# Strided-patch embedding, two attention layers and two mixture-of-experts layers, forward pass

A Trainium2 kernel in raw Bass, and a series of changes to it. Each change is traced through the code, then its result is given.

The kernel embeds windows of 25 samples at stride 12 and takes 128 images, in 16 groups of 8, through ReLU attention, a mixture-of-experts layer, rotary softmax attention and a second mixture-of-experts layer. In the first stage SP loads groups into three `image` buffers, DVE's `part` rearranges them into `cols`, and PE sums 25 taps into `sum_bank` for units of 16 images. In the last stage DVE gathers a group's sum in `osb`, PE transposes it into the PSUM bank `back`, DVE adds `h` into `fin[g % 2]`, and SP stores that tile to `out`. Every stage gives each compute engine its own instruction stream, and named semaphores such as `parted`, `o_ready`, `o_turned`, `added` and `sent` order the engines against each other and against the DMAs.

## The inputs

The reference program's inputs, by name, type and shape:

~~~text
x: float32 [128, 1, 64, 1000]
L0_tok_weight: float32 [1600, 64]
L0_tok_bias: float32 [64]
L0_attn_Wq: float32 [64, 64]
L0_attn_Wk: float32 [64, 64]
L0_attn_Wv: float32 [64, 64]
L0_attn_Wo: float32 [64, 64]
L0_ffn_router_w1: float32 [64, 32]
L0_ffn_router_b1: float32 [32]
L0_ffn_router_w2: float32 [32, 6]
L0_ffn_router_b2: float32 [6]
L0_ffn_expert_w1: float32 [6, 64, 64]
L0_ffn_expert_b1: float32 [6, 64]
L0_ffn_expert_w2: float32 [6, 64, 64]
L0_ffn_expert_b2: float32 [6, 64]
L0_ffn_expert_w3: float32 [6, 64, 64]
L0_ffn_expert_b3: float32 [6, 64]
L1_attn_Wq_comp: float32 [64, 64]
L1_attn_Wkv_comp: float32 [64, 64]
L1_attn_Wqc: float32 [64, 48]
L1_attn_Wqr: float32 [64, 16]
L1_attn_Wkc: float32 [64, 48]
L1_attn_Wkr: float32 [64, 16]
L1_attn_Wv: float32 [64, 64]
L1_ffn_router_w: float32 [8, 64]
L1_ffn_w1: float32 [8, 64, 64]
L1_ffn_b1: float32 [8, 64]
L1_ffn_w2: float32 [8, 64, 64]
L1_ffn_b2: float32 [8, 64]
~~~

## The kernel

This version passes the check below. Parts that the changes do not touch are left out, as marked.

~~~python
from contextlib import ExitStack
import concourse.bass as bass
import numpy as np
from concourse import mybir
F32 = mybir.dt.float32
F32R = mybir.dt.float32r
BF16 = mybir.dt.bfloat16
ALU = mybir.AluOpType
ACT = mybir.ActivationFunctionType
AX_X = mybir.AxisListType.X
B = 128
R = 64
T = 1000
PW, SW = 25, 12
L = (T - PW) // SW + 1
D = 64
G = 8
NG = B // G
NPAIR = G // 2
HALF = NPAIR * L
E0, E1 = 6, 8
EP = 8
RH = 32
ROPE0 = 48
EPS = 1e-5
BIG = 1e30
CP = 32
NR = 3 * CP
UNIT = 16
NU = B // UNIT
NBLOCK = L + (PW - 1) // SW
MULTIPLY_IN, SCALE_IN = (2, 3), (4, 5)
RING = 3
AHEAD = 3
def constants():
    l = np.arange(L)
    count = np.maximum(l, 1).astype(np.float32)
    relu_mask = (l[:, None] <= l[None, :]).astype(np.float32) / count[None, :]
    causal_bias = np.where(l[None, :] <= l[:, None], 0.0, -BIG).astype(np.float32)
    half = (D - ROPE0) // 2
    theta = (np.float32(1.0) / np.power(np.float32(10000.0), np.arange(half, dtype=np.float32) / np.float32(half))).astype(np.float32)
    angle = (np.arange(L, dtype=np.float32)[:, None] * theta[None, :]).astype(np.float32)
    cos, sin = np.cos(angle).astype(np.float32), np.sin(angle).astype(np.float32)
    rope = np.zeros((2, 2, 2, D - ROPE0, L), np.float32)
    place = np.zeros((2, 2, 2, D - ROPE0, 2, D), np.float32)
    for r in range(D - ROPE0):
        rope[:, 0, :, r], rope[:, 1, :, r] = cos[:, r // 2], sin[:, r // 2]
        for s in (0, 1):
            place[:, 0, s, r, s, ROPE0 + r] = 1.0
            place[:, 1, s, r, s, ROPE0 + r + 1 - 2 * (r % 2)] = 1.0 - 2.0 * (r % 2)
    out = {
        "c_ident": np.eye(128, dtype=np.float32),
        "c_relu_mask": relu_mask,
        "c_causal_bias": causal_bias,
        "c_rope": rope.reshape(128, L),
        "c_place": place.reshape(128, 128),
    }
    for tag, E in (("0", E0), ("1", E1)):
        sel = np.zeros((2, 2, CP, E // 2, 2, D), np.float32)
        part = np.zeros((3, CP, 3), np.float32)
        for i in range(3):
            part[i, :, i] = 1.0
            for e in range(E):
                sel[0, 0, EP * i + e, e // 2, e % 2, :] = 1.0
                sel[1, 0, EP * i + e, e // 2, (e + (E == E0)) % 2, :] = 1.0
        out["c_sel" + tag] = sel.reshape(4 * CP, E // 2 * 2 * D)
        out["c_part" + tag] = part.reshape(NR, 3)
        out["c_first" + tag] = np.tile((E - np.arange(E)).astype(np.float32), (L, 1))
    return out
def in_groups(step, first=0):
    for g in range(first, NG):
        step(g)
def exists(g):
    return 0 <= g < NG
def wait(eng, sem, value):
    if value > 0:
        eng.wait_ge(sem, value)
def go(program, stops=-1):
    while stops and next(program, program) is not program:
        stops -= 1
class Chain:
    def __init__(self, eng, sem):
        self.eng, self.sem, self.k = eng, sem, 0
    def mark(self, ins):
        ins.then_inc(self.sem, 1)
        self.k += 1
    def settle(self):
        if self.k:
            self.eng.wait_ge(self.sem, self.k)
    def __call__(self, ins):
        self.mark(ins)
        self.settle()
class Tiles:
    pass
def slots(t, g):
    return t[:, g * G:g * G + G, :]
def slot(t, g, b):
    return t[:, g * G + b, :]
def column(t, g, b):
    return t[:, g * G + b:g * G + b + 1]
def build(nc, A, out):
    with ExitStack() as ctx:
        def sb(name, shape, dt=F32):
            return ctx.enter_context(nc.sbuf_tensor(name, shape, dt))
        psum = ctx.enter_context(nc.psum_tensor("bank", [128, 8, 512], F32))
# ... lines 106 to 114 left out
        def sem(name):
            return ctx.enter_context(nc.semaphore(name))
# ... lines 117 to 123 left out
        with ExitStack() as inner:
            P = stage_patches(nc, A, inner, sem, banks, h, stats, ident, ident16, attn, moe, norm[0])
        Z = zeroed_tiles(sb, sem)
        R = stage_relu_attention(nc, ctx, sem, psum, h, stats, ident, attn, norm[0], norm[1], Z, P)
        with ExitStack() as inner:
            M = stage_moe(nc, inner, sem, psum, h, stats, ident, ident16, 0, moe[0], norm[1], norm[2], Z, R, None, moe[1])
            S = stage_rope_attention(nc, inner, sem, psum, h, stats, ident, attn[1], norm[2], norm[3], Z, M)
        with ExitStack() as inner:
            N = stage_moe(nc, inner, sem, psum, h, stats, ident, ident16, 1, moe[1], norm[3], None, Z, S, out, None)
        S.behind = N
        with nc.Block() as block:
            @block.sync
            def _(sp):
                P.sync(sp)
                N.sync(sp)
            @block.gpsimd
            def _(pool):
                for stage in (P, R, M, S, N):
                    stage.gpsimd(pool)
# ... lines 143 to 234 left out
def zeroed_tiles(sb, sem):
    Z = Tiles()
# ... lines 237 to 243 left out
def stage_patches(nc, A, stack, new_sem, banks, h, stats, ident, ident16, attn, moe, following):
    def sb(name, shape, dt=F32):
        return stack.enter_context(nc.sbuf_tensor(name, shape, dt))
    def sem(name):
        return new_sem(name)
    x = A["x"].rearrange("(k s) o r t -> (s o r) k t", s=2)
    image = [sb(f"image{p}", [128, NPAIR, T]) for p in range(3)]
    cols = [sb(f"cols{p}", [128, SW, UNIT // 2, NBLOCK]) for p in (0, 1)]
    weight = sb("tok_weight", [128, PW, D])
    bias = sb("tok_bias", [128, 1])
    fm = [[sb(f"tok_fm{p}{s}", [128, HALF]) for s in (0, 1)] for p in (0, 1)]
    loaded = [[sem(f"image_loaded{p}{q}") for q in (0, 1)] for p in range(3)]
    weights, consts = sem("weights_loaded"), sem("consts_loaded")
    parted = sem("image_parted")
    summed = sem("patches_summed")
    activated = sem("patches_activated")
    turned = sem("patches_turned")
    stored = sem("patches_stored")
    own = sem("patches_own")
    sum_bank = [banks[0:2], banks[2:4]]
    turn_bank = banks[4:6]
    w = A["L0_tok_weight"].rearrange("(r c) d -> r c d", c=PW)
    b1 = A["L0_tok_bias"].rearrange("(d a) -> d a", a=1)
    def sync(sp):
        def load(g):
            for q in (0, 1):
                sp.dma_start(image[g % 3][:, 2 * q:2 * q + 2, :], x[:, NPAIR * g + 2 * q:NPAIR * g + 2 * q + 2, :]).then_inc(loaded[g % 3][q], 16)
        for g in range(3):
            load(g)
        def step(g):
            if exists(g + 3):
                sp.wait_ge(parted, 2 * g + 2)
                load(g + 3)
        in_groups(step)
        for W in moe:
            W.load(sp)
    def gpsimd(pool):
        for W in (*attn, *moe):
            W.clear(pool)
        for f in range(AHEAD):
            following.normalise(pool, f)
    def scalar(act):
        for s in (0, 1):
            act.dma_start(weight[s * R:(s + 1) * R, :, :], w).then_inc(weights, 16)
        for s in (0, 1):
            act.dma_start(bias[s * D:(s + 1) * D, :], b1).then_inc(consts, 16)
        act.dma_start(ident[:], A["c_ident"]).then_inc(consts, 16)
        act.wait_ge(consts, 3 * 16)
        for u in range(NU):
            act.wait_ge(summed, u + 1)
            if u >= 2:
                act.wait_ge(turned, u - 1)
            for s in (0, 1):
                act.activation(fm[u % 2][s][:], sum_bank[u % 2][s][:, 0:HALF], ACT.Gelu, bias=bias[:]).then_inc(activated, 1)
            if u == 0:
                for W in attn:
                    W.load(act)
            yield
    def tensor(pe):
        pe.wait_ge(weights, 2 * 16)
        def turn(u):
            if u == 0:
                pe.wait_ge(consts, 3 * 16)
            if u >= 1:
                pe.wait_ge(stored, u)
            for s in (0, 1):
                pe.wait_ge(activated, 2 * u + 1 + s)
                for j in range(NPAIR):
                    mm = pe.transpose(turn_bank[s][0:L, 128 * j:128 * j + 128], fm[u % 2][s][:, L * j:L * j + L], ident[:])
            mm.then_inc(turned, 1)
        def window(u, c, s, t, j0, j1):
            m = c // SW
            return pe.matmul(sum_bank[u % 2][s][t * D:(t + 1) * D, L * j0:L * j1], weight[s * R:(s + 1) * R, c, :],
                             cols[u % 2][s * R:(s + 1) * R, c % SW, 2 * j0 + t:2 * j1:2, m:m + L],
                             start=(c == 0), stop=(c == PW - 1))
        for u in range(NU):
            if u == 0:
                for j in (0, 2):
                    pe.wait_ge(parted, j + 2)
                    for c in range(PW):
                        for s in (0, 1):
                            for t in (0, 1):
                                mm = window(u, c, s, t, j, j + 2)
            else:
                pe.wait_ge(parted, 4 * u + 4)
                if u >= 2:
                    pe.wait_ge(activated, 2 * u - 2)
                for c in range(PW):
                    if u == NU - 1 and c == 9:
                        turn(u - 1)
                    if u == NU - 1 and c in (13, 18):
                        yield
                    for s in (0, 1):
                        for t in (0, 1):
                            mm = window(u, c, s, t, 0, NPAIR)
            mm.then_inc(summed, 1)
            if 1 <= u < NU - 1:
                turn(u - 1)
            if u in MULTIPLY_IN:
                k = MULTIPLY_IN.index(u)
                for i in (0, 1):
                    attn[i].multiply(pe, k, banks[6 + i])
            yield
        turn(NU - 1)
    def vector(dve):
        scale = following.scale(dve, 0)
        def part(g, q):
            u, k = g // 2, NPAIR * (g % 2) + 2 * q
            dve.wait_ge(loaded[g % 3][q], g // 3 * 16 + 16)
            if u >= 2:
                dve.wait_ge(summed, u - 1)
            src, dst = image[g % 3][:, 2 * q:2 * q + 2, :], cols[u % 2][:, :, k:k + 2, :]
            dve.tensor_copy(dst[:, :, :, 0:NBLOCK - 1], src[:, :, 0:(NBLOCK - 1) * SW].rearrange("p k (m c) -> p c k m", c=SW))
            dve.tensor_copy(dst[:, 0, :, NBLOCK - 1:NBLOCK], src[:, :, (NBLOCK - 1) * SW:(NBLOCK - 1) * SW + 1]).then_inc(parted, 1)
        def store(u):
            dve.wait_ge(turned, u + 1)
            for s in (0, 1):
                ins = dve.tensor_copy(h[:, UNIT * u + s:UNIT * u + UNIT:2, :], turn_bank[s][0:L, :].rearrange("p (b d) -> p b d", d=D))
            ins.then_inc(stored, 1)
        def statistics(g):
            dve.wait_ge(stored, g // 2 + 1)
            for b in range(G):
                ins = dve.bn_stats(slot(stats, g, b), slot(h, g, b))
            ins.then_inc(following.counted, 1)
        for i in range(4):
            part(i // 2, i % 2)
        dve.wait_ge(consts, 3 * 16)
        dve.tensor_copy(ident16[:], ident[:]).then_inc(own, 1)
        for u in range(NU):
            if u + 1 < NU:
# ... lines 374 to 392 left out
    P = Tiles()
# ... lines 394 to 396 left out
class LayerNorm:
# ... lines 398 to 407 left out
    def mark(self, ins):
        self.k += 1
        ins.then_inc(self.own, 1)
    def link(self, dve, ins):
        self.mark(ins)
        dve.wait_ge(self.own, self.k)
    def scale(self, dve, part):
# ... lines 415 to 439 left out
        self.link(dve, dve.scalar_tensor_tensor(q, q, -0.5 * 0.375 ** 3, var, ALU.mult, ALU.mult))
        dve.scalar_tensor_tensor(self.rstd[:, cols], q, 1.5 * 0.375, d, ALU.add, ALU.mult).then_inc(self.scaled, 1)
    def count(self, dve, g):
        for b in range(G):
            ins = dve.bn_stats(slot(self.stats, g, b), slot(self.h, g, b))
        ins.then_inc(self.counted, 1)
    def rows(self, g):
        return self.xn[g % 3][:].rearrange("p (b d) -> p b d", d=D)
    def normalise(self, pool, g):
        pool.wait_ge(self.scaled, 1 + sum(end <= g for end in self.ends))
        wait(pool, self.normed, g)
        mean, rstd = (t[:, G * g:G * g + G].unsqueeze(2) for t in (self.mean, self.rstd))
        pool.tensor_tensor(self.centred[:], slots(self.h, g), mean.broadcast_to([L, G, D]), ALU.subtract).then_inc(self.shifted, 1)
        pool.wait_ge(self.shifted, g + 1)
        if self.halves:
            pool.tensor_tensor(self.rows(g).rearrange("p (j s) d -> p s j d", s=2), self.centred[:].rearrange("p (s j) d -> p s j d", s=2),
                               self.rstd[:, G * g:G * g + G].rearrange("p (s j) -> p s j", s=2).unsqueeze(3).broadcast_to([L, 2, NPAIR, D]),
                               ALU.mult).then_inc(self.normed, 1)
        else:
            pool.tensor_tensor(self.rows(g), self.centred[:], rstd.broadcast_to([L, G, D]), ALU.mult).then_inc(self.normed, 1)
def relu_weights(nc, A, sb, sem, ident):
    W = Tiles()
# ... lines 462 to 467 left out
    def clear(pool):
        for t in (W.qk, W.vo):
            pool.memset(t[:], 0.0).then_inc(cleared, 1)
    def load(eng):
        for i, n in enumerate(("L0_attn_Wq", "L0_attn_Wk", "L0_attn_Wv", "L0_attn_Wo")):
            eng.dma_start(raw[:, i, :], A[n]).then_inc(loaded, 16)
        eng.dma_start(W.mask[:], A["c_relu_mask"]).then_inc(loaded, 16)
    def multiply(pe, k, bank):
        if k == 0:
            pe.wait_ge(loaded, 5 * 16)
            for s in (0, 1):
                pe.matmul(bank[s * D:(s + 1) * D, s * D:(s + 1) * D], raw[:, 0, :], raw[:, 1, :], start=True, stop=True)
            pe.transpose(bank[0:D, 3 * D:4 * D], raw[:, 3, :], ident[0:D, 0:D]).then_inc(in_bank, 1)
        else:
            pe.wait_ge(placed, 3)
            for s in (0, 1):
                mm = pe.matmul(bank[s * D:(s + 1) * D, s * D:(s + 1) * D], raw[:, 2, :], wo_t[:], start=True, stop=True)
            mm.then_inc(in_bank, 1)
    def place(dve, k, bank):
        dve.wait_ge(cleared, 2)
        dve.wait_ge(in_bank, k + 1)
        for s in (0, 1):
            block = slice(s * D, (s + 1) * D)
            dve.tensor_copy((W.vo if k else W.qk)[block, block], bank[block, block]).then_inc(placed, 1)
        if k == 0:
            dve.tensor_copy(wo_t[:], bank[0:D, 3 * D:4 * D]).then_inc(placed, 1)
    W.clear, W.load, W.multiply, W.put = clear, load, multiply, place
    W.placed, W.n_placed = placed, 5
    return W
def rope_weights(nc, A, sb, sem, ident):
    W = Tiles()
# ... lines 499 to 506 left out
    def clear(pool):
        pool.memset(W.w[:], 0.0).then_inc(cleared, 1)
    def load(eng):
        for i, n in enumerate(("L1_attn_Wq_comp", "L1_attn_Wkv_comp")):
            eng.dma_start(comp[:, i, :], A[n]).then_inc(loaded, 16)
        for i, n in enumerate(("L1_attn_Wqc", "L1_attn_Wkc")):
            eng.dma_start(heads[:, i, 0:ROPE0], A[n]).then_inc(loaded, 16)
        for i, n in enumerate(("L1_attn_Wqr", "L1_attn_Wkr")):
            eng.dma_start(heads[:, i, ROPE0:D], A[n]).then_inc(loaded, 16)
        eng.dma_start(heads[:, 2, :], A["L1_attn_Wv"]).then_inc(loaded, 16)
        eng.dma_start(W.rope[:], A["c_rope"]).then_inc(loaded, 16)
        eng.dma_start(W.place[:], A["c_place"]).then_inc(loaded, 16)
        eng.dma_start(W.bias[:], A["c_causal_bias"]).then_inc(loaded, 16)
    def multiply(pe, k, bank):
        if k == 0:
            pe.wait_ge(loaded, 10 * 16)
            for i in (0, 1):
                mm = pe.transpose(bank[0:D, D * i:D * i + D], comp[:, i, :], ident[0:D, 0:D])
            mm.then_inc(in_bank, 1)
        else:
# ... lines 527 to 530 left out
            mm.then_inc(in_bank, 1)
    def place(dve, k, bank):
        dve.wait_ge(in_bank, k + 1)
        if k == 0:
            dve.tensor_copy(comp_t[:], bank[0:D, 0:2 * D].rearrange("p (i d) -> p i d", d=D)).then_inc(placed, 1)
            return
        dve.wait_ge(cleared, 1)
        for s in (0, 1):
            rows, cols = slice(s * D, (s + 1) * D), slice(s * D, (s + 1) * D)
            for i in (0, 1):
                dve.tensor_copy(W.w[rows, i, s * D:s * D + ROPE0], bank[rows, D * i:D * i + ROPE0]).then_inc(placed, 1)
                for a in (0, 1):
                    at = D * i + (2 * a + s) * (D - ROPE0)
                    dve.tensor_copy(W.w[rows, 2, at:at + D - ROPE0], bank[rows, D * i + ROPE0:D * i + D]).then_inc(placed, 1)
            dve.tensor_copy(W.w[rows, 3, cols], bank[rows, 2 * D:3 * D]).then_inc(placed, 1)
    W.clear, W.load, W.multiply, W.put = clear, load, multiply, place
    W.placed, W.n_placed = placed, 15
    return W
def stage_relu_attention(nc, stack, new_sem, psum, h, stats, ident, weights, mine, following, Z, before):
    def sb(name, shape, dt=F32):
        return stack.enter_context(nc.sbuf_tensor(name, shape, dt))
    def sem(name):
        return new_sem("ra_" + name)
    xt = [sb(f"ra_xt{p}", [128, HALF]) for p in (0, 1)]
    q = [sb(f"ra_q{p}", [128, HALF]) for p in (0, 1)]
    W = weights[0]
# ... lines 557 to 570 left out
    def gpsimd(pool):
        pool.wait_ge(before.parted, 4 * NU)
        for t in (*v, *Z.ct, Z.cp, Z.rh):
            pool.memset(t[:], 0.0).then_inc(Z.pool_cleared, 1)
        pool.wait_ge(Z.pool_cleared, 8)
        pool.memset(Z.rh[2 * RH:2 * RH + 1, :], 1.0).then_inc(Z.pool_cleared, 1)
        pool.wait_ge(Z.pool_cleared, 9)
        def step(f):
            wait(pool, x_turned, f - 2)
            mine.normalise(pool, f)
        for f in range(AHEAD, NG):
            step(f)
            if f == NG - 2:
                pool.wait_ge(normed, NG - 1)
                following.normalise(pool, 0)
                pool.wait_ge(following.normed, 1)
        pool.wait_ge(normed, NG)
        for f in range(1, AHEAD):
            following.normalise(pool, f)
    def scalar(act):
        def copy_x(g):
            act.wait_ge(x_turned, g + 1)
            act.activation(xt[g % 2][:], x_bank[:, 0:HALF], ACT.Copy).then_inc(x_ready, 1)
        def copy_qv(g):
            act.wait_ge(q_done, g + 1)
            wait(act, scored, g - 1)
            act.activation(q[g % 2][:], q_bank[:, 0:HALF], ACT.Copy).then_inc(q_ready, 1)
            act.wait_ge(v_done, g + 1)
            wait(act, mixed, g - 2)
            if g == 0:
                act.wait_ge(Z.pool_cleared, 4)
            act.activation(v[g % 3][0:L, :], v_bank[0:L, :], ACT.Copy).then_inc(v_ready, 1)
        copy_x(0)
        copy_x(1)
        yield
        copy_qv(0)
        def step(g):
            if exists(g + 2):
                copy_x(g + 2)
            if exists(g + 1):
                copy_qv(g + 1)
        for g in range(NG):
            step(g)
            yield
# ... lines 615 to 634 left out
        def image(b):
            at = 128 * (b % NPAIR) + D * (b // NPAIR)
            return slice(at, at + D)
# ... lines 638 to 681 left out
        def add(g):
            dve.wait_ge(mixed, g + 1)
            dve.tensor_tensor(slots(h, g), o_bank[g % 2][0:L, :].rearrange("p (b d) -> p b d", d=D), slots(h, g), ALU.add).then_inc(added, 1)
        def statistics(g):
            dve.wait_ge(added, g + 1)
            for b in range(G):
                ins = dve.bn_stats(slot(stats, g, b), slot(h, g, b))
            ins.then_inc(following.counted, 1)
        def weigh(g):
            dve.wait_ge(scored, g + 1)
            wait(dve, mixed, g - 1)
            dve.scalar_tensor_tensor(
                pt[g % 2][0:L], s_bank, 0.0, W.mask[:].unsqueeze(1).broadcast_to([L, G, L]), ALU.max, ALU.mult).then_inc(weighed, 1)
# ... lines 695 to 710 left out
    R = Tiles()
# ... lines 712 to 714 left out
def stage_rope_attention(nc, stack, new_sem, psum, h, stats, ident, W, mine, following, Z, before):
    def sb(name, shape, dt=F32):
        return stack.enter_context(nc.sbuf_tensor(name, shape, dt))
    def sem(name):
        return new_sem("sa_" + name)
# ... lines 720 to 755 left out
    SCALE = float(D) ** -0.5
    S = Tiles()
    def gpsimd(pool):
        def step(f):
            wait(pool, x_turned, f - 2)
            mine.normalise(pool, f)
        in_groups(step, AHEAD)
        pool.wait_ge(normed, NG)
        for f in range(AHEAD):
            following.normalise(pool, f)
    def scalar(act):
        def copy_x(g):
            act.wait_ge(x_turned, g + 1)
            act.activation(xt[g % 2][:], xo_bank[:, 0:HALF], ACT.Copy).then_inc(x_ready, 1)
        def copy_qk(g):
            act.wait_ge(qk_done, g + 1)
            wait(act, scored, g - 1)
            act.activation(qk[g % 2][:], qk_bank, ACT.Copy).then_inc(qk_ready, 1)
        def copy_v(g):
            act.wait_ge(v_done, g + 1)
            wait(act, mixed, g - 3)
            act.activation(v[g % 4][0:L, :], rv_bank[0:L, :], ACT.Copy).then_inc(v_ready, 1)
        def copy_p(g):
            act.wait_ge(p_turned, g + 1)
            wait(act, mixed, g - 1)
            act.activation(pt[g % 2][0:L], p_bank.rearrange("p c (b l) -> p c b l", l=L), ACT.Copy).then_inc(p_ready, 1)
        def raise_(g):
            act.wait_ge(shifted, g + 1)
            wait(act, p_turned, g - 1)
            wait(act, shared, g - 1)
            for b in range(G):
                act.activation(prob[g % 2][:, b, :], masked[g % 2][:, b, :], ACT.Exp, bias=low[g % 2][:, b:b + 1], scale=SCALE,
                               accum_out=total[g % 2][:, b:b + 1]).then_inc(raised, 1)
        copy_x(0)
        copy_x(1)
        yield
        act.activation(unused[:], W.bias[:, 0:1], ACT.Exp)
        copy_qk(0)
        copy_v(0)
        copy_x(2)
        copy_qk(1)
        copy_v(1)
        for g in range(NG):
            if exists(g - 1) and g - 1 < NG - 2:
                copy_p(g - 1)
            if exists(g + 3):
                copy_x(g + 3)
            yield
            raise_(g)
            if exists(g + 2):
                copy_qk(g + 2)
                copy_v(g + 2)
            yield
        copy_p(NG - 1)
# ... lines 810 to 831 left out
        def project_v(g):
            pe.wait_ge(r_turned, g + 1)
            for j in range(NPAIR):
                mm = pe.matmul(rv_bank[0:L, 128 * j:128 * j + 128], xt[g % 2][:, L * j:L * j + L], w[:, 3, :], start=True, stop=True)
            mm.then_inc(v_done, 1)
# ... lines 837 to 853 left out
        def image(b):
            at = 128 * (b % NPAIR) + D * (b // NPAIR)
            return slice(at, at + D)
# ... lines 857 to 901 left out
    def vector(dve):
        def rope_parts(g):
            dve.wait_ge(r_done, g + 1)
            wait(dve, qk_done, g)
            dve.tensor_tensor(turned[:], rv_bank[:, 0:HALF].rearrange("p (j l) -> p j l", l=L),
                              rope[:].unsqueeze(1).broadcast_to([128, NPAIR, L]), ALU.mult).then_inc(r_turned, 1)
        def mask(g):
            dve.wait_ge(scored, g + 1)
            wait(dve, raised, G * g - G)
            dve.tensor_tensor(masked[g % 2][:], s_bank, bias[:].unsqueeze(1).broadcast_to([L, G, L]), ALU.add).then_inc(biased, 1)
            dve.wait_ge(biased, g + 1)
            dve.tensor_reduce(top[:], masked[g % 2][:], AX_X, ALU.max).then_inc(topped, 1)
            dve.wait_ge(topped, g + 1)
            dve.tensor_scalar(low[g % 2][:], top[:], -SCALE, None, ALU.mult).then_inc(shifted, 1)
        def add(g):
            dve.wait_ge(raised, G * g + G)
            dve.reciprocal(share[:], total[g % 2][:]).then_inc(shared, 1)
# ... lines 919 to 922 left out
            dve.wait_ge(scaled, g + 1)
            dve.tensor_tensor(slots(h, g), mixed_sb[:], slots(h, g), ALU.add).then_inc(added, 1)
        def copy_p(g):
            dve.wait_ge(p_turned, g + 1)
            wait(dve, mixed, g - 1)
            dve.tensor_copy(pt[g % 2][0:L], p_bank.rearrange("p c (b l) -> p c b l", l=L)).then_inc(p_ready, 1)
        def statistics(g):
            dve.wait_ge(added, g + 1)
            for b in range(G):
                ins = dve.bn_stats(slot(stats, g, b), slot(h, g, b))
            ins.then_inc(following.counted, 1)
# ... lines 934 to 965 left out
def moe_weights(nc, A, sb, sem, layer):
    last = layer == 1
    E = E1 if last else E0
    NP = E // 2
    tag = f"m{layer}_"
    W = Tiles()
    W.w1 = sb(tag + "w1", [128, E, D])
    W.b1 = sb(tag + "b1", [128, NP])
    S = 1 if last else 2
    RC = 2 * EP if last else 2 * RH
# ... lines 976 to 993 left out
    def clear(pool):
        for i, t in enumerate(zeroed):
            pool.memset(t[:], 0.0).then_inc(W.cleared, 1)
            pool.wait_ge(W.cleared, i + 1)
    def load(eng):
        def get(dst, src):
            W.n_loads += 1
            eng.dma_start(dst, src).then_inc(W.loaded, 16)
        w_in, b_in = A["L1_ffn_w1" if last else "L0_ffn_expert_w1"], A["L1_ffn_b1" if last else "L0_ffn_expert_b1"]
        w_out, b_out = A["L1_ffn_w2" if last else "L0_ffn_expert_w3"], A["L1_ffn_b2" if last else "L0_ffn_expert_b3"]
        eng.wait_ge(W.cleared, len(zeroed))
        with nc.allow_non_contiguous_dma(reason="small biases"):
            for s in (0, 1):
# ... lines 1007 to 1027 left out
    def prepare(dve):
        done = 0
        def link(ins):
            nonlocal done
            done += 1
            ins.then_inc(W.prepared, 1)
            dve.wait_ge(W.prepared, done)
        dve.wait_ge(W.loaded, W.n_loads * 16)
        link(dve.tensor_copy(W.sel[:], W.sel_raw[:]))
        yield
# ... lines 1038 to 1051 left out
def stage_moe(nc, stack, new_sem, psum, h, stats, ident, ident16, layer, W, mine, following, Z, before, out, later):
    last = layer == 1
    E = E1 if last else E0
    NP = E // 2
    LAST = NP - 1
    FRONT = 4
    if last:
        ROUTE = {(0, 0): (2,), (0, 2): (3,), (0, 3): (4,), (1, 0): (5,), (1, 1): (6,), (1, 2): (7, 0), (1, 3): (1,)}
        FIRST_ROUTE = {(0, 0): (0, 1), (0, 1): (2,), (0, 2): (3,), (0, 3): (4,)}
        COMBINE, SECOND = 3, (0, 1)
        SCALE_MINE, SCALE_NEXT = ({(0, 2): 3, (0, 3): 3}, {(1, 1): 1, (2, 3): 1, (3, 1): 1, (4, 3): 1, (5, 1): 1, (6, 3): 1}), ()
        COUNT, PREPARE = {}, ()
    else:
        ROUTE = {(0, 0): (0, 1), (0, 1): (2,), (0, 2): (3, 4), (1, 0): (5, 6), (1, 1): (7,)}
        FIRST_ROUTE = ROUTE
        COMBINE, SECOND = 2, (0, 1)
        SCALE_MINE = {(1, 0): 2, (1, 1): 1, (1, 2): 3}, {(3, 0): 2, (5, 0): 2, (7, 0): 2}
        SCALE_NEXT = {(11, 0): 2, (11, 2): 1, (13, 0): 2, (13, 2): 1}, {}
        PREPARE = ((5, 2), (7, 2), (9, 0), (9, 2))
        COUNT = {(0, LAST): NG - 1}
    def pair_of(g, r):
        return g // 2 + 2 if last and r < 2 and g % 2 else (g + 2) // 2 if g % 2 == 0 else (g + 1) // 2
    def sb(name, shape, dt=F32):
        return stack.enter_context(nc.sbuf_tensor(f"m{layer}_{name}", shape, dt))
    def sem(name):
        return new_sem(f"m{layer}_{name}")
# ... lines 1078 to 1099 left out
    def turn_bank(f):
        return psum[:, (0, 2, 3, 2, 0)[f], :] if last and f <= FRONT else front
# ... lines 1102 to 1113 left out
    h1_done, h1_ready = sem("h1_done"), sem("h1_ready")
    h2_done, h2_ready = sem("h2_done"), sem("h2_ready")
    cb_done = sem("cb_done")
    hm_ready = sem("hm_ready")
    o_pairs = sem("o_pairs")
    o_done = sem("o_done")
    o_even = sem("o_even")
    o_ready = sem("o_ready")
    o_turned = sem("o_turned")
    added = sem("added")
    chain = sem("chain")
    sent = [sem(f"sent{p}") for p in (0, 1)] if last else None
    def sync(sp):
        if last:
            dst = out.rearrange("b l d -> l b d")
            def step(g):
                sp.wait_ge(added, g + 1)
                sp.dma_start(dst[:, G * g:G * g + G, :], fin[g % 2][:]).then_inc(sent[g % 2], 16)
            in_groups(step)
            for p in (0, 1):
                sp.wait_ge(sent[p], NG // 2 * 16)
    def gpsimd(pool):
        def step(f):
            wait(pool, x_turned, f - 2)
            if last and f > FRONT + 1:
                pool.wait_ge(hm_ready, NP * (f - FRONT - 2) + 1)
            mine.normalise(pool, f)
        in_groups(step, AHEAD)
        if following is not None:
            pool.wait_ge(normed, NG)
            for f in range(AHEAD):
                following.normalise(pool, f)
    def scalar(act):
        def copy_x(f):
            act.wait_ge(x_turned, f + 1)
            if last:
                wait(act, o_ready, f - FRONT - 1)
            else:
                wait(act, h1_done, (f - FRONT - 1) * NP)
            act.activation(xt[f % len(xt)][:], turn_bank(f)[:, 0:HALF], ACT.Copy).then_inc(x_ready, 1)
        def router_hidden(f):
            if f == 0:
                act.wait_ge(Z.pool_cleared, 9)
            act.wait_ge(r_done, f + 1)
            wait(act, routed, f)
            act.activation(rh[0:2 * RH, :], front[0:2 * RH, 0:HALF], ACT.Relu, bias=W.br1[:]).then_inc(r_ready, 1)
        def exponents(n):
            act.wait_ge(lg_read, 2 * n + 2)
            act.activation(ev[:], lg[n % 2][:], ACT.Exp).then_inc(exp_a, 1)
# ... lines 1163 to 1168 left out
        def round_part(n, i):
            if i == 0:
                act.wait_ge(cw_ready, n + 1)
                act.wait_ge(c_turned, 2 * n)
            else:
                act.wait_ge(rest_ready, 2 * n + i)
            act.activation(cp[:, :, :, i * EP:i * EP + E], (cw if i == 0 else rest)[:].unsqueeze(2).broadcast_to([L, 2 * G, 3, E]),
                           ACT.Copy).then_inc(cp_ready if i == 2 else rounded, 1)
        def combine(g):
            act.wait_ge(c_turned, g + 1)
            wait(act, o_done, g - 1)
            act.activation(ct[g % 2][0:NR, :, :], back[0:NR, 0:G * L // 2].bitcast(BF16).rearrange("p (b l) -> p b l", l=L),
                           ACT.Copy).then_inc(c_ready, 1)
# ... lines 1182 to 1186 left out
        def hidden2(g, k):
# ... lines 1188 to 1192 left out
            ins.then_inc(h2_ready, 1)
        def output(g):
            act.wait_ge(o_done, g + 1)
            wait(act, o_turned, g)
            act.activation(osb[:], o_bank[:, 0:HALF], ACT.Copy).then_inc(o_ready, 1)
        act.wait_ge(prepared, W.n_prepared)
        if last:
# ... lines 1200 to 1236 left out
                            router_hidden(f)
                    if (g % 2, k) == (1, 2) and exists(f):
                        exponents((g + 3) // 2)
                if (g % 2, k) == SECOND and exists(g + 2):
                    weight_of_second(g // 2 + 1)
                if k == COMBINE and exists(g + 1):
                    combine(g + 1)
                if last:
                    if k == 0 and g and exists(f):
                        copy_x(f)
                    if g % 2 and k < 3 and exists(g + 1):
                        round_part((g + 1) // 2, k)
        if not last:
            yield
            output(NG - 1)
    def tensor(pe):
        def turn(f):
            pe.wait_ge(normed, f + 1)
            if last and f <= FRONT:
                if f in (0, FRONT):
                    pe.wait_ge(before.scaled, NG if f else NG - 4)
                elif f < 3:
                    pe.wait_ge(before.qk_ready, NG)
                else:
                    pe.wait_ge(x_ready, 2)
# ... lines 1262 to 1268 left out
        def router(f):
            pe.wait_ge(x_ready, f + 1)
            pe.matmul(front[0:2 * RH, 0:HALF], W.wr[:], xt[f % len(xt)][:], start=True, stop=True).then_inc(r_done, 1)
        def logits(f):
            pe.wait_ge(x_ready if last else r_ready, f + 1)
# ... lines 1274 to 1282 left out
        def turn_combine(g):
            pe.wait_ge(cp_ready, g // 2 + 1)
            if g >= 2:
                pe.wait_ge(added, g - 1)
            elif last:
                wait(pe, c_ready, g)
# ... lines 1289 to 1321 left out
        def sum_pair(g, k):
            pe.wait_ge(hm_ready, g * NP + k + 1)
            if k == 0:
                wait(pe, o_ready, g)
                if g == 0 and not last:
                    pe.wait_ge(before.added, NG)
            for s in (0, 1):
                cols = slice(s * D, (s + 1) * D)
# ... lines 1330 to 1336 left out
        def finish_sum(g):
            for s in (0, 1):
# ... lines 1339 to 1343 left out
                else:
                    mm = pe.matmul(o_bank[cols, 0:HALF], W.bo[0:NR, :], ct[g % 2][0:NR, s:G:2, :], start=False, stop=True)
            mm.then_inc(o_done, 1)
        def turn_output(g):
            pe.wait_ge(o_ready, g + 1)
            if not last and exists(g + 1 + FRONT):
                pe.wait_ge(lg_read, g + 2 + FRONT)
            else:
                pe.wait_ge(c_ready, min(g + 2, NG))
            if g == NG - 1:
                pe.wait_ge(added, g)
            for j in range(NPAIR):
                mm = pe.transpose(back[0:L, 128 * j:128 * j + 128], osb[:, L * j:L * j + L], ident[:])
            mm.then_inc(o_turned, 1)
        pe.wait_ge(prepared, W.n_prepared)
        if last:
            turn(0)
            yield
            turn(1)
            yield
            pe.wait_ge(before.v_ready, NG)
            logits(0)
            yield
            turn(2)
            logits(1)
# ... lines 1369 to 1377 left out
        else:
# ... lines 1379 to 1386 left out
            yield
        def pair_before(g, k, step):
            if k:
                step(g, k - 1)
            elif exists(g - 1):
                step(g - 1, LAST)
        def step0(g):
            f = g + FRONT
            for k in range(NP):
# ... lines 1396 to 1400 left out
                if (g, k) == (0, 0):
                    pe.wait_ge(before.added, NG - 1)
                layer2(g, k)
                if (g, k) == (NG - 1, LAST):
# ... lines 1405 to 1455 left out
    def vector(dve):
        ch = Chain(dve, chain)
        def wide(t, n=2 * G):
            return t.unsqueeze(2).broadcast_to([L, n, E])
        firsts = W.first[:].unsqueeze(1).broadcast_to([L, 2 * G, E])
        def take_logits(f):
# ... lines 1462 to 1464 left out
            if last:
                dve.tensor_copy(here, bank).then_inc(lg_read, 1)
                return
            ch(dve.tensor_reduce(top[:, f % 2, :], bank, AX_X, ALU.max))
            dve.tensor_tensor(here, bank, wide(top[:, f % 2, :], G), ALU.subtract).then_inc(lg_read, 1)
        def split(n, i):
            at = slice(i * EP, i * EP + E)
# ... lines 1472 to 1489 left out
        def route_last(n, r):
# ... lines 1491 to 1512 left out
            if r == 5:
# ... lines 1514 to 1517 left out
                ch(dve.tensor_tensor(s2[:], s2[:], wide(small[:, 7, :]), ALU.mult))
                dve.tensor_tensor(cw[:], s1[:], s2[:], ALU.add).then_inc(cw_ready, 1)
                dve.wait_ge(cw_ready, n + 1)
            if r >= 6:
                split(n, r - 6)
        def route(n, k):
# ... lines 1524 to 1532 left out
            if k == 1:
                ch.mark(dve.reciprocal(small[:, 6, :], small[:, 5, :]))
                ch(dve.scalar_tensor_tensor(rest[:], s1[:], -4.0, ev[:], ALU.mult, ALU.add))
                ch(dve.tensor_reduce(second, rest[:], AX_X, ALU.max))
                dve.scalar_tensor_tensor(small[:, 3, :], second, -1.0, small[:, 6, :], ALU.add, ALU.mult).then_inc(exp_in, 1)
                ch.mark(dve.tensor_tensor(idx[:], rest[:], wide(second), ALU.subtract))
            if k == 2:
# ... lines 1540 to 1553 left out
        def weigh(g, k):
            n = g * NP + k
            dve.wait_ge(cb_done, n + 1)
            dve.wait_ge(h1_ready if last else h2_ready, n + 1)
            wait(dve, o_pairs, n + 1 - NP)
            src = h1 if last else h2
            dve.tensor_tensor(hm[k][:], cb_bank, src[n % RING][:], ALU.mult).then_inc(hm_ready, 1)
        def output(g):
            dve.wait_ge(o_done, g + 1)
            wait(dve, o_turned, g)
            dve.tensor_tensor(osb[:], o_banks[0], xt[g % len(xt)][:], ALU.add).then_inc(o_even, 1)
            dve.wait_ge(o_even, g + 1)
            dve.tensor_tensor(osb[:], o_banks[1], osb[:], ALU.add).then_inc(o_ready, 1)
        def residual(g):
            dve.wait_ge(o_turned, g + 1)
            if last and g >= 2:
                dve.wait_ge(sent[g % 2], g // 2 * 16)
            dst = fin[g % 2][:] if last else slots(h, g)
            dve.tensor_tensor(dst, back[0:L, :].rearrange("p (b d) -> p b d", d=D), slots(h, g), ALU.add).then_inc(added, 1)
        def statistics(g):
            dve.wait_ge(added, g + 1)
            for b in range(G):
                ins = dve.bn_stats(slot(stats, g, b), slot(h, g, b))
            ins.then_inc(following.counted, 1)
        def count(g):
            dve.wait_ge(before.added, g + 1)
            mine.count(dve, g)
        prepare = None if last else later.prepare(dve)
# ... lines 1582 to 1602 left out
        else:
# ... lines 1604 to 1617 left out
            yield
        def step(g):
            f = g + FRONT
            for k in range(NP):
                if k == 1 and last and exists(g - 1):
                    output(g - 1)
                if k == (2 if last else 1) and exists(f):
                    take_logits(f)
                if k == 3 and exists(g - 1) and last:
                    residual(g - 1)
                for r in (FIRST_ROUTE if g == 0 else ROUTE).get((g % 2, k), ()):
                    if exists(2 * pair_of(g, r)):
                        (route_last if last else route)(pair_of(g, r), r)
                if not last and g % 2 == 1 and k and exists(g - 4 + k):
                    statistics(g - 4 + k)
                if k == 1 and exists(g - 1) and not last:
                    residual(g - 1)
                if (g, k) in PREPARE:
                    go(prepare, 1)
                for part, pieces in enumerate(SCALE_MINE):
                    go(scale_mine[part], pieces.get((g, k), 0))
                for part, pieces in enumerate(SCALE_NEXT):
                    go(scale_next[part], pieces.get((g, k), 0))
                weigh(g, k)
                if (g, k) in COUNT:
                    count(COUNT[g, k])
        in_groups(step)
        if last:
            output(NG - 1)
        else:
            statistics(NG - 2)
            yield
        residual(NG - 1)
    M = Tiles()
    M.sync, M.gpsimd, M.scalar, M.tensor, M.vector = sync, gpsimd, scalar, tensor, vector
    M.added, M.x_ready = added, x_ready
    return M
_INS = [
    "x", "L0_tok_weight", "L0_tok_bias", "L0_attn_Wq", "L0_attn_Wk", "L0_attn_Wv", "L0_attn_Wo",
    "L0_ffn_router_w1", "L0_ffn_router_b1", "L0_ffn_router_w2", "L0_ffn_router_b2",
    "L0_ffn_expert_w1", "L0_ffn_expert_b1", "L0_ffn_expert_w2", "L0_ffn_expert_b2", "L0_ffn_expert_w3", "L0_ffn_expert_b3",
    "L1_attn_Wq_comp", "L1_attn_Wkv_comp", "L1_attn_Wqc", "L1_attn_Wqr", "L1_attn_Wkc", "L1_attn_Wkr", "L1_attn_Wv",
    "L1_ffn_router_w", "L1_ffn_w1", "L1_ffn_b1", "L1_ffn_w2", "L1_ffn_b2",
]
def kernel(**inputs):
# ... lines 1663 to 1666 left out
    for name in _INS:
        a = np.ascontiguousarray(inputs[name])
        arrays[f"in_{name}_dram"] = a
        A[name] = nc.dram_tensor(f"in_{name}_dram", a.shape, mybir.dt.from_np(a.dtype), kind="ExternalInput").ap()
    for name, a in constants().items():
        arrays[f"{name}_dram"] = np.ascontiguousarray(a)
        A[name] = nc.dram_tensor(f"{name}_dram", a.shape, mybir.dt.from_np(a.dtype), kind="ExternalInput").ap()
    out = nc.dram_tensor("out_0_dram", (B, L, D), F32, kind="ExternalOutput").ap()
# ... lines 1675 to 1678 left out
~~~

## The check

Each version is built for the chip and then run in the instruction-level simulator with its race detector on. The run must end, and the outputs must be finite and agree with the reference within bounds. A version can fail by a data race (a PSUM bank conflict among them), a semaphore race, a deadlock, NaN or inf, wrong values, a read of memory that it has not written, or a refusal by the build. The simulator fills memory that was never written with NaN and refuses most reads of bytes that still belong to an earlier tile.

## Change 1, to the kernel above

This one passes the check and is taken as given; some later changes start from it.

~~~diff
--- before.py
+++ after.py
@@ -1564,6 +1564,19 @@
             dve.tensor_tensor(osb[:], o_banks[0], xt[g % len(xt)][:], ALU.add).then_inc(o_even, 1)
             dve.wait_ge(o_even, g + 1)
             dve.tensor_tensor(osb[:], o_banks[1], osb[:], ALU.add).then_inc(o_ready, 1)
+        def output_half(i):
+            g, cols = NG - 1, slice(i * HALF // 2, (i + 1) * HALF // 2)
+            dve.wait_ge(o_done, g + 1)
+            wait(dve, o_turned, g)
+            dve.tensor_tensor(osb[:, cols], o_banks[0][:, cols], xt[g % len(xt)][:, cols], ALU.add).then_inc(o_even, 1)
+            dve.wait_ge(o_even, g + 1 + i)
+            dve.tensor_tensor(osb[:, cols], o_banks[1][:, cols], osb[:, cols], ALU.add).then_inc(o_ready, 1)
+        def residual_half(i):
+            g, images = NG - 1, slice(NPAIR * i, NPAIR * (i + 1))
+            dve.wait_ge(o_turned, g + 1 + i)
+            dve.wait_ge(sent[1], g // 2 * 16)
+            dve.tensor_tensor(fin[1][:, images, :], (front if i else back)[0:L, 256 * i:256 * (i + 1)].rearrange("p (b d) -> p b d", d=D), slots(h, g)[:, images, :],
+                              ALU.add).then_inc(added, 1)
         def residual(g):
             dve.wait_ge(o_turned, g + 1)
             if last and g >= 2:
~~~

## Change 2, on top of change 1

~~~diff
--- before.py
+++ after.py
@@ -31,6 +31,7 @@
 NBLOCK = L + (PW - 1) // SW
 MULTIPLY_IN, SCALE_IN = (2, 3), (4, 5)
 RING = 3
+FIRST = 9
 AHEAD = 3
 def constants():
     l = np.arange(L)
@@ -254,7 +255,8 @@
     fm = [[sb(f"tok_fm{p}{s}", [128, HALF]) for s in (0, 1)] for p in (0, 1)]
     loaded = [[sem(f"image_loaded{p}{q}") for q in (0, 1)] for p in range(3)]
     weights, consts = sem("weights_loaded"), sem("consts_loaded")
-    parted = sem("image_parted")
+    parted, half_parted = sem("image_parted"), sem("image_half_parted")
+    later_weights = sem("later_weights_loaded")
     summed = sem("patches_summed")
     activated = sem("patches_activated")
     turned = sem("patches_turned")
@@ -284,7 +286,10 @@
             following.normalise(pool, f)
     def scalar(act):
         for s in (0, 1):
-            act.dma_start(weight[s * R:(s + 1) * R, :, :], w).then_inc(weights, 16)
+            act.dma_start(weight[s * R:(s + 1) * R, 0:FIRST, :], w[:, 0:FIRST, :]).then_inc(weights, 16)
+        act.wait_ge(loaded[0][0], 16)
+        for s in (0, 1):
+            act.dma_start(weight[s * R:(s + 1) * R, FIRST:PW, :], w[:, FIRST:PW, :]).then_inc(later_weights, 16)
         for s in (0, 1):
             act.dma_start(bias[s * D:(s + 1) * D, :], b1).then_inc(consts, 16)
         act.dma_start(ident[:], A["c_ident"]).then_inc(consts, 16)
@@ -318,12 +323,16 @@
                              start=(c == 0), stop=(c == PW - 1))
         for u in range(NU):
             if u == 0:
-                for j in (0, 2):
-                    pe.wait_ge(parted, j + 2)
+                for j0, j1 in ((0, 1), (1, NPAIR)):
+                    pe.wait_ge(parted if j0 else half_parted, NPAIR if j0 else 1)
                     for c in range(PW):
+                        if j0 == 0 and c == SW // 2:
+                            pe.wait_ge(parted, 1)
+                        if j0 == 0 and c == FIRST:
+                            pe.wait_ge(later_weights, 2 * 16)
                         for s in (0, 1):
                             for t in (0, 1):
-                                mm = window(u, c, s, t, j, j + 2)
+                                mm = window(u, c, s, t, j0, j1)
             else:
                 pe.wait_ge(parted, 4 * u + 4)
                 if u >= 2:
@@ -353,7 +362,12 @@
             if u >= 2:
                 dve.wait_ge(summed, u - 1)
             src, dst = image[g % 3][:, 2 * q:2 * q + 2, :], cols[u % 2][:, :, k:k + 2, :]
-            dve.tensor_copy(dst[:, :, :, 0:NBLOCK - 1], src[:, :, 0:(NBLOCK - 1) * SW].rearrange("p k (m c) -> p c k m", c=SW))
+            blocks = src[:, :, 0:(NBLOCK - 1) * SW].rearrange("p k (m c) -> p c k m", c=SW)
+            if g == 0 and q == 0:
+                dve.tensor_copy(dst[:, 0:SW // 2, :, 0:NBLOCK - 1], blocks[:, 0:SW // 2]).then_inc(half_parted, 1)
+                dve.tensor_copy(dst[:, SW // 2:SW, :, 0:NBLOCK - 1], blocks[:, SW // 2:SW])
+            else:
+                dve.tensor_copy(dst[:, :, :, 0:NBLOCK - 1], blocks)
             dve.tensor_copy(dst[:, 0, :, NBLOCK - 1:NBLOCK], src[:, :, (NBLOCK - 1) * SW:(NBLOCK - 1) * SW + 1]).then_inc(parted, 1)
         def store(u):
             dve.wait_ge(turned, u + 1)
@@ -1123,15 +1137,19 @@
     added = sem("added")
     chain = sem("chain")
     sent = [sem(f"sent{p}") for p in (0, 1)] if last else None
+    def store_half(eng, i):
+        b = G * (NG - 1) + NPAIR * i
+        eng.dma_start(out.rearrange("b l d -> l b d")[:, b:b + NPAIR, :], fin[1][:, NPAIR * i:NPAIR * (i + 1), :]).then_inc(sent[1], 16)
     def sync(sp):
         if last:
             dst = out.rearrange("b l d -> l b d")
-            def step(g):
+            for g in range(NG - 1):
                 sp.wait_ge(added, g + 1)
                 sp.dma_start(dst[:, G * g:G * g + G, :], fin[g % 2][:]).then_inc(sent[g % 2], 16)
-            in_groups(step)
+            sp.wait_ge(added, NG)
+            store_half(sp, 0)
             for p in (0, 1):
-                sp.wait_ge(sent[p], NG // 2 * 16)
+                sp.wait_ge(sent[p], (NG // 2 + p) * 16)
     def gpsimd(pool):
         def step(f):
             wait(pool, x_turned, f - 2)
@@ -1246,7 +1264,10 @@
                         copy_x(f)
                     if g % 2 and k < 3 and exists(g + 1):
                         round_part((g + 1) // 2, k)
-        if not last:
+        if last:
+            act.wait_ge(added, NG + 1)
+            store_half(act, 1)
+        else:
             yield
             output(NG - 1)
     def tensor(pe):
@@ -1353,7 +1374,13 @@
             if g == NG - 1:
                 pe.wait_ge(added, g)
             for j in range(NPAIR):
-                mm = pe.transpose(back[0:L, 128 * j:128 * j + 128], osb[:, L * j:L * j + L], ident[:])
+                bank = back
+                if last and g == NG - 1 and j >= 2:
+                    bank = front
+                    if j == 2:
+                        mm.then_inc(o_turned, 1)
+                        pe.wait_ge(o_ready, NG + 1)
+                mm = pe.transpose(bank[0:L, 128 * j:128 * j + 128], osb[:, L * j:L * j + L], ident[:])
             mm.then_inc(o_turned, 1)
         pe.wait_ge(prepared, W.n_prepared)
         if last:
@@ -1656,11 +1683,14 @@
                     count(COUNT[g, k])
         in_groups(step)
         if last:
-            output(NG - 1)
+            for i in (0, 1):
+                output_half(i)
+            for i in (0, 1):
+                residual_half(i)
         else:
             statistics(NG - 2)
             yield
-        residual(NG - 1)
+            residual(NG - 1)
     M = Tiles()
     M.sync, M.gpsimd, M.scalar, M.tensor, M.vector = sync, gpsimd, scalar, tensor, vector
     M.added, M.x_ready = added, x_ready
~~~

The change splits the first unit's weight loads, copies and matmuls, and finishes the last group in two halves, with the second half transposed into `front`. Two things are to be checked: whether every earlier use of `front` has ended before `turn_output` writes it, and whether the waits on `half_parted`, `parted` and `later_weights` cover everything the first unit's `window` calls read.

For `f` above `FRONT`, `turn_bank(f)` is `front`; `copy_x(f)` reads it on ACT and raises `x_ready`. `logits(15)`, on which group 15's routing rests, waits for `x_ready` 16, so all 16 copies end before `turn_output(15)`. DVE's `take_logits(15)` belongs to step 11, ahead of `output_half(1)`, which raises `o_ready` to 17. PE waits for that 17 before writing `front`. The Trainium skill, "PSUM — Partial Sum Buffer", gives VectorE a strict FIFO and has matmuls complete in program order, so these uses are over. `residual_half(1)` waits for `o_turned` 17, from the transpose for `j` of 3, and reads the matching columns 256 to 511. `sent[1]` receives 7 + 2 DMAs, the 144 that `sync` awaits.

`half_parted` follows phases 0 to 5 of slots 0 and 1, read by taps 0 to 5. From tap 6, `parted` 1 stands behind all three copies of `part(0, 0)`, including block 83 for tap 24. `parted` 4 covers slots 2 to 7. `weights` 32 brings taps 0 to 8, and `later_weights` 32 brings taps 9 to 24. Every operand is in place.

Verdict: it passes the check.

Result: the version passed the check.

## Change 3, on top of change 1

~~~diff
--- before.py
+++ after.py
@@ -31,6 +31,7 @@
 NBLOCK = L + (PW - 1) // SW
 MULTIPLY_IN, SCALE_IN = (2, 3), (4, 5)
 RING = 3
+FIRST = 9
 AHEAD = 3
 def constants():
     l = np.arange(L)
@@ -1353,7 +1354,13 @@
             if g == NG - 1:
                 pe.wait_ge(added, g)
             for j in range(NPAIR):
-                mm = pe.transpose(back[0:L, 128 * j:128 * j + 128], osb[:, L * j:L * j + L], ident[:])
+                bank = back
+                if last and g == NG - 1 and j >= 2:
+                    bank = front
+                    if j == 2:
+                        mm.then_inc(o_turned, 1)
+                        pe.wait_ge(o_ready, NG + 1)
+                mm = pe.transpose(bank[0:L, 128 * j:128 * j + 128], osb[:, L * j:L * j + L], ident[:])
             mm.then_inc(o_turned, 1)
         pe.wait_ge(prepared, W.n_prepared)
         if last:
@@ -1656,11 +1663,14 @@
                     count(COUNT[g, k])
         in_groups(step)
         if last:
-            output(NG - 1)
+            for i in (0, 1):
+                output_half(i)
+            for i in (0, 1):
+                residual_half(i)
         else:
             statistics(NG - 2)
             yield
-        residual(NG - 1)
+            residual(NG - 1)
     M = Tiles()
     M.sync, M.gpsimd, M.scalar, M.tensor, M.vector = sync, gpsimd, scalar, tensor, vector
     M.added, M.x_ready = added, x_ready
~~~

The change makes the last group's output, transposes and residual run in two halves, the second through `front`, adds the constant `FIRST`, and leaves `sync` as it was. Two things are to be checked: whether the wait on `added` before the last DMA in `sync` covers both halves of `fin[1]`, and whether every earlier use of `front` has ended before `turn_output` writes it.

In `sync`, the step for `g` of 15 runs `sp.wait_ge(added, g + 1)`, a wait for 16, and then sends the whole of `fin[1][:]`, eight images, to `out`. The residuals of groups 0 to 14 leave `added` at 15. `residual_half(0)` writes images 0 to 3 and raises it to 16; `residual_half(1)` writes images 4 to 7 and raises it to 17.

So the DMA is released after the first half alone. `residual_half(1)` waits for `o_turned` 17 and for `sent[1]` at `g // 2 * 16`, which is 112. The seven stores of the odd groups 1 to 13 already supply 112; the store of group 15 would complete at 128. Neither side waits for the other, so the DMA may read images 4 to 7 of `fin[1]` while DVE writes them, and may send group 13's values.

For `front`, `logits(15)` waits for `x_ready` 16, hence for every `copy_x`, and PE waits for `o_ready` 17, which DVE raises after all its `take_logits` calls. That place holds. The access to `fin[1]` remains a data race.

Verdict: it fails with a data race.

Result: the version failed with a data race.

~~~text
RaceCondition: Single-core race (core 0)
WRITE(m1_fin1) without proper synchronization with prior op READ(m1_fin1) that updates m1_sent1 to 128, but this WRITE only waited on m1_sent1 >= 112. The prior op is SDMA packets on HWDGE queue of SP (qSPDynamicHW) engines 0,1 (#101 on engine 0).
Prior Instruction I-184 :  SP DMACopy wait:S[m1_added]>=16 out=[dt.float32@out_0_dram_set+629760:[[64, 82], [5248, 8], [1, 64]]] in=[dt.float32@m1_fin1_set:[[512, 82], [64, 8], [1, 64]]] queue=qSPDynamicHW mode=Copy oob_is_err=True cce_op=AluOpType.bypass single_packet=False ant_dge_precooked=True  update:S[m1_sent1]+=16
[cut]
~~~

## Change 4, on top of change 2

~~~diff
--- before.py
+++ after.py
@@ -286,10 +286,7 @@
             following.normalise(pool, f)
     def scalar(act):
         for s in (0, 1):
-            act.dma_start(weight[s * R:(s + 1) * R, 0:FIRST, :], w[:, 0:FIRST, :]).then_inc(weights, 16)
-        act.wait_ge(loaded[0][0], 16)
-        for s in (0, 1):
-            act.dma_start(weight[s * R:(s + 1) * R, FIRST:PW, :], w[:, FIRST:PW, :]).then_inc(later_weights, 16)
+            act.dma_start(weight[s * R:(s + 1) * R, :, :], w).then_inc(weights, 16)
         for s in (0, 1):
             act.dma_start(bias[s * D:(s + 1) * D, :], b1).then_inc(consts, 16)
         act.dma_start(ident[:], A["c_ident"]).then_inc(consts, 16)
@@ -323,16 +320,12 @@
                              start=(c == 0), stop=(c == PW - 1))
         for u in range(NU):
             if u == 0:
-                for j0, j1 in ((0, 1), (1, NPAIR)):
-                    pe.wait_ge(parted if j0 else half_parted, NPAIR if j0 else 1)
+                for j in (0, 2):
+                    pe.wait_ge(parted, j + 2)
                     for c in range(PW):
-                        if j0 == 0 and c == SW // 2:
-                            pe.wait_ge(parted, 1)
-                        if j0 == 0 and c == FIRST:
-                            pe.wait_ge(later_weights, 2 * 16)
                         for s in (0, 1):
                             for t in (0, 1):
-                                mm = window(u, c, s, t, j0, j1)
+                                mm = window(u, c, s, t, j, j + 2)
             else:
                 pe.wait_ge(parted, 4 * u + 4)
                 if u >= 2:
~~~

The change restores the single load of `weight` and the first unit's matmuls over two pairs at a time, while `part` keeps its split copy with the increment of `half_parted`. Two things are to be checked: whether the waits on `parted` alone cover all the copies into `cols` that the first unit reads, and whether the wait on `weights` covers every row and column of `weight`.

`part(0, 0)` issues three copies: phases 0 to 5 with `half_parted`, phases 6 to 11, and block 83 of phase 0 with `parted`. The first unit's other three calls issue two copies and raise `parted` once, on the last. The Trainium skill, "PSUM — Partial Sum Buffer", gives VectorE a strict FIFO queue, so each count of `parted` stands behind every copy of its call. The four calls fill slots 0–1, 2–3, 4–5 and 6–7 of `cols[0]`. For `j` of 0, PE waits for `parted` 2 and reads slots 0 to 3; for `j` of 2 it waits for 4 and reads slots 4 to 7. `parted` alone covers the unit, block 83 for tap 24 included.

`weight` has 128 rows and 25 taps. The DMA for `s` of 0 fills rows 0 to 63 and that for `s` of 1 rows 64 to 127, each across all taps. Each adds 16, and `pe.wait_ge(weights, 2 * 16)` asks for 32, which needs both in full. ACT no longer waits for `loaded[0][0]`, but DVE's own `loaded` waits still guard every image read. All operands arrive first.

Verdict: it passes the check.

Result: the version passed the check.
